# A change to a kernel

A Trainium2 kernel in Tile. Each change is traced through the code before it is run; then its result is given, and at the end why.

## The inputs

The reference program's inputs, by name, type and shape:

~~~text
x: float32 [4, 64, 64, 256]
L0_conv_in_w: float32 [256, 256]
L0_conv_in_b: float32 [256]
L0_conv_out_w: float32 [256, 256]
L0_conv_out_b: float32 [256]
L0_conv_off_w: float32 [256, 144]
L0_conv_off_b: float32 [144]
L0_conv_mask_w: float32 [256, 72]
L0_conv_mask_b: float32 [72]
L0_conv_dw_k: float32 [256, 1, 3, 3]
L0_conv_bn_g: float32 [256]
L0_conv_bn_b: float32 [256]
L0_conv_bn_m: float32 [256]
L0_conv_bn_v: float32 [256]
L1_attn_Wt: float32 [256, 32]
L1_attn_Wx: float32 [32, 256]
L1_attn_bh: float32 [32]
L1_attn_Wa: float32 [32, 1]
L1_attn_ba: float32 [1]
L1_ffn_attention_mask: float32 [8, 1, 1, 4096]
L1_ffn_wr: float32 [256, 1]
L1_ffn_br: float32 [1]
L1_ffn_w1: float32 [256, 1024]
L1_ffn_b1: float32 [1024]
L1_ffn_w2: float32 [1024, 256]
L1_ffn_b2: float32 [256]
~~~

## The kernel

This version passes the check below. Parts that the changes do not touch are left out, as marked.

~~~python
from contextlib import ExitStack
import concourse.bass as bass
import concourse.tile as tile
from concourse import mybir
from concourse._compat import with_exitstack
from concourse.masks import make_identity
F32 = mybir.dt.float32
I32 = mybir.dt.int32
AF = mybir.ActivationFunctionType
ALU = mybir.AluOpType
AX = mybir.AxisListType
PSUM = bass.MemoryType.PSUM
P = 128
NB, H, W, C = 4, 64, 64, 256
L = H * W
NT = L // P
CC = C // P
# ... lines 18 to 29 stand in the diff
NSEL = L // 2 - 1
NSORT = L // 2
@with_exitstack
# ... lines 33 to 45 stand in the diff
    y_d = scratch("y", [NSORT, C])
    const = ctx.enter_context(tc.tile_pool(name="const", bufs=1))
    def load_const(pool, name, shape, src):
        t = pool.tile(shape, F32, name=name)
        nc.sync.dma_start(out=t, in_=src)
        return t
    def load_columns(pool, name, src):
        n = src.shape[0] // P
        return load_const(pool, name, [P, n, 1], src.rearrange("(k p o) -> p k o", p=P, o=1))
    def load_rows(pool, name, src):
# ... lines 56 to 63 stand in the diff
        nc.vector.reciprocal(r, r)
        return r
    with ExitStack() as pa:
        ca = pa.enter_context(tc.tile_pool(name="ca", bufs=1))
        big = pa.enter_context(tc.tile_pool(name="big", bufs=1))
        ld = pa.enter_context(tc.tile_pool(name="ld", bufs=3))
        wk = pa.enter_context(tc.tile_pool(name="wk", bufs=2))
# ... lines 71 to 85 stand in the diff
        bnm = load_columns(ca, "bnm", a["L0_conv_bn_m"])
        bnv = load_columns(ca, "bnv", a["L0_conv_bn_v"])
        bns = inv_std(ca, bnv.rearrange("p k o -> p (k o)"), CC, "bns")
        nc.vector.tensor_mul(bns, bns, bng.rearrange("p k o -> p (k o)"))
        bnsh = ca.tile([P, CC], F32, name="bnsh")
        nc.vector.tensor_mul(bnsh, bns, bnm.rearrange("p k o -> p (k o)"))
        nc.vector.tensor_sub(bnsh, bnb.rearrange("p k o -> p (k o)"), bnsh)
        gavg = ca.tile([P, P // 8, 8], F32, name="gavg")
        nc.gpsimd.memset(gavg, 0.125)
        for base, sign in ((0, 1), (7, -1)):
            nc.gpsimd.affine_select(
# ... lines 97 to 118 stand in the diff
            st = sm.tile([P, CC, 8, 6], F32, tag="st", name="st")
            for s in range(8):
                xt = ld.tile([P, 4, C], F32, tag="xt", name="xt")
                nc.sync.dma_start(
                    out=xt, in_=x_d[n, s * 512 : (s + 1) * 512].rearrange("(t p) c -> p t c", p=P)
                )
                for k in range(CC):
                    pt = ps_t.tile([P, 4, P], F32, tag="pt", name="pt")
                    for t in range(4):
                        nc.tensor.transpose(pt[:, t, :], xt[:, t, k * P : (k + 1) * P], ident)
                    ptf = pt.rearrange("p t q -> p (t q)")
                    nc.vector.bn_stats(st[:, k, s, :], ptf)
                    nc.scalar.copy(
                        xn[:, k, 1 + 8 * s : 9 + 8 * s, 1 : 1 + W],
                        ptf.rearrange("p (r w) -> p r w", w=W),
                    )
            mv = sm.tile([P, CC, 2], F32, tag="mv", name="mv")
            for k in range(CC):
                nc.vector.bn_aggr(mv[:, k, :], st[:, k].rearrange("p s f -> p (s f)"))
            gavgf = gavg.rearrange("p a b -> p (a b)")
            pg = ps_g.tile([P, CC], F32, tag="pg", name="pg")
            nc.tensor.matmul(pg, gavgf, mv[:, :, 0], start=True, stop=True)
            gm = sm.tile([P, CC], F32, tag="gm", name="gm")
            nc.vector.tensor_copy(gm, pg)
            gv = sm.tile([P, CC], F32, tag="gv", name="gv")
            nc.vector.tensor_sub(gv, mv[:, :, 0], gm)
            nc.vector.tensor_mul(gv, gv, gv)
            nc.vector.tensor_add(gv, gv, mv[:, :, 1])
            pg2 = ps_g.tile([P, CC], F32, tag="pg", name="pg2")
            nc.tensor.matmul(pg2, gavgf, gv, start=True, stop=True)
            gr = inv_std(sm, pg2, CC, "gr")
            for k in range(CC):
                inner = xn[:, k, 1 : 1 + H, 1 : 1 + W]
                nc.vector.tensor_scalar(
                    inner, inner, gm[:, k : k + 1], gr[:, k : k + 1], ALU.subtract, ALU.mult
                )
            for s in range(8):
                for f in range(CC):
# ... lines 157 to 187 stand in the diff
                    acc = x1[:, k].rearrange("p (r w) -> p r w", w=W)
                    for tap in range(K2):
                        src = xn[:, k, 16 * s + tap // 3 : 16 * s + tap // 3 + 16, tap % 3 : tap % 3 + W]
                        if tap == 0:
                            nc.vector.tensor_scalar(acc, src, dwk[:, k, 0:1], None, ALU.mult)
                        else:
                            nc.vector.scalar_tensor_tensor(
                                acc, src, dwk[:, k, tap : tap + 1], acc, ALU.mult, ALU.add
                            )
# ... lines 197 to 265 stand in the diff
    b1 = load_columns(cb, "b1", a["L1_ffn_b1"])
    b2 = load_rows(cb, "b2", a["L1_ffn_b2"])
    wr = load_rows(cb, "wr", a["L1_ffn_wr"].rearrange("d o -> (d o)"))
    br = load_rows(cb, "br", a["L1_ffn_br"])
    ba = load_rows(cb, "ba", a["L1_attn_ba"])
    wt4 = cb.tile([P, CC, 4, U], F32, name="wt4")
    wx4 = cb.tile([P, CC, 4, U], F32, name="wx4")
    bh4 = cb.tile([P, 1], F32, name="bh4")
    wa4 = cb.tile([P, 1], F32, name="wa4")
    wxr = load_const(cb, "wxr", [U, C], a["L1_attn_Wx"])
    for j in range(4):
        nc.sync.dma_start(out=wt4[:, :, j, :], in_=a["L1_attn_Wt"].rearrange("(k p) u -> p k u", p=P))
        nc.sync.dma_start(
            out=bh4[U * j : U * (j + 1)], in_=a["L1_attn_bh"].rearrange("(u o) -> u o", o=1)
        )
        nc.sync.dma_start(out=wa4[U * j : U * (j + 1)], in_=a["L1_attn_Wa"])
    for k in range(CC):
        px = ps_t.tile([P, U], F32, tag="pt", name="px")
        nc.tensor.transpose(px, wxr[:, k * P : (k + 1) * P], ident[:U, :U])
        for j in range(4):
            nc.vector.tensor_copy(wx4[:, k, j, :], px)
    wsel = cb.tile([P, 8, U], F32, name="wsel")
    nc.gpsimd.memset(wsel, 1.0)
    for base, sign in ((0, 1), (U - 1, -1)):
        nc.gpsimd.affine_select(
            out=wsel, in_=wsel, compare_op=ALU.is_ge, fill=0.0, base=base,
            pattern=[[128 * sign, 8], [-U * sign, U]], channel_multiplier=sign,
        )
    nc.vector.tensor_scalar(wsel, wsel, wa4, None, ALU.mult)
    tri = cb.tile([P, P], F32, name="tri")
    nc.gpsimd.memset(tri, 1.0)
    nc.gpsimd.affine_select(
        out=tri, in_=tri, compare_op=ALU.is_gt, fill=0.0, base=0, pattern=[[-1, P]], channel_multiplier=1
# ... lines 299 to 354 stand in the diff
            nc.vector.tensor_scalar(
                v[:, i, :], v[:, i, :], mv[:, i, 0:1], r[:, i : i + 1], ALU.subtract, ALU.mult
            )
    def row_stats(mv, row):
        st = sb.tile([P, 6], F32, tag="st", name="st2")
        nc.vector.bn_stats(st, row)
        nc.vector.bn_aggr(mv, st)
    def load_tokens(v, src):
        for s in range(8):
            nc.sync.dma_start(
                out=v[:, 4 * s : 4 * s + 4, :],
                in_=src[s * 512 : (s + 1) * 512].rearrange("(t p) c -> p t c", p=P),
            )
    def transpose4(dst, src):
        for k in range(CC):
            pt = ps_t.tile([P, 4, P], F32, tag="pt", name="ptt")
            for t in range(4):
                nc.tensor.transpose(pt[:, t, :], src[:, t, k * P : (k + 1) * P], ident)
            nc.vector.tensor_copy(dst[:, k, :], pt.rearrange("p t q -> p (t q)"))
    def attention_prep(n):
        v = one.tile([P, NT, C], F32, tag="v", name="v")
        load_tokens(v, t_d[n])
        mv = two.tile([P, NT, 2], F32, tag="mv", name="mv1")
        for i in range(NT):
            row_stats(mv[:, i, :], v[:, i, :])
        normalise(v, mv)
# ... lines 381 to 387 stand in the diff
                nc.tensor.matmul(
                    pk, wx4[:, k].rearrange("p j u -> p (j u)"), vT[:, k, :],
                    start=(k == 0), stop=(k == CC - 1),
                )
            nc.scalar.copy(kT[:, s * 512 : (s + 1) * 512], pk)
            pq = ps_m.tile([P, 512], F32, tag="pm", name="pq")
            for k in range(CC):
                nc.tensor.matmul(
                    pq, wt4[:, k].rearrange("p j u -> p (j u)"), vT[:, k, :],
                    start=(k == 0), stop=(k == CC - 1),
                )
            pq4 = pq.rearrange("p (i j) -> p j i", j=4)
            for j in range(4):
                b = slice(U * j, U * (j + 1))
                nc.vector.tensor_scalar(
                    qb[b, s * P : (s + 1) * P], pq4[b, j, :], bh4[b], None, ALU.add
                )
        mv2 = two.tile([P, NT, 2], F32, tag="mv2", name="mv2")
        return v, kT, qb, mv2
    def attention_tile(n, i, v, kT, qb, mv2, beside):
        al = one.tile([P, L], F32, tag="al", name="al")
        mx = sb.tile([P, 8], F32, tag="mx", name="mx")
        for h in range(L // KH):
            pa = [ps_a.tile([P, 512], F32, tag=f"pa{c}", name=f"pa{c}") for c in range(4)]
            for s in range(8):
                if s % 4 == 1:
                    next(beside, None)
                for pair in ((0, 1), (2, 3)):
                    th = []
                    for cg in pair:
                        q = i * U + 8 * cg + s
                        t = thp.tile([P, KH], F32, tag="th", name="th")
                        nc.scalar.activation(
                            t, kT[:, h * KH : (h + 1) * KH], AF.Tanh, bias=qb[:, q : q + 1]
                        )
                        th.append(t)
                    for c in range(4):
                        for cg, t in zip(pair, th):
                            nc.tensor.matmul(
                                pa[c][U * cg : U * (cg + 1), :], wsel[:, s, :],
                                t[:, c * 512 : (c + 1) * 512], start=(s == 0), stop=(s == 7),
                            )
            for c in range(4):
                o = h * KH + c * 512
                nc.vector.tensor_scalar(
                    al[:, o : o + 512], pa[c], ba, None, ALU.add, ALU.max,
                    accum_out=mx[:, 4 * h + c : 4 * h + c + 1],
                )
        nm = sb.tile([P, 1], F32, tag="nm", name="nm")
        nc.vector.tensor_reduce(nm, mx, AX.X, ALU.max, negate=True)
        es = sb.tile([P, 1], F32, tag="es", name="es")
        nc.scalar.activation(al, al, AF.Exp, bias=nm, accum_out=es)
        nc.vector.reciprocal(es, es)
        pv = ps_m.tile([P, C], F32, tag="pm", name="pv")
        for b in range(8):
            pt = ps_t.tile([P, 4, P], F32, tag="pt", name="pe")
            for c in range(4):
                nc.tensor.transpose(pt[:, c, :], al[:, rows(4 * b + c)], ident)
            eT = sb.tile([P, 4, P], F32, tag="eT", name="eT")
            nc.vector.tensor_copy(eT, pt)
# ... lines 448 to 452 left out
        tr = sb.tile([P, C], F32, tag="tr", name="tr")
        nc.sync.dma_start(out=tr, in_=t_d[n][rows(i)])
        t2 = sb.tile([P, C], F32, tag="tt", name="t2")
        nc.vector.scalar_tensor_tensor(t2, pv, es, tr, ALU.mult, ALU.add)
        nc.sync.dma_start(out=t2_d[n][rows(i)], in_=t2)
        row_stats(mv2[:, i, :], t2)
    def feed_forward(n, mv2):
        v = one.tile([P, NT, C], F32, tag="v", name="v2")
        load_tokens(v, t2_d[n])
        normalise(v, mv2)
        wa = two.tile([P, NT], F32, tag="wa", name="wa")
        for i in range(NT):
            pr = sb.tile([P, C], F32, tag="tr", name="pr")
            nc.vector.scalar_tensor_tensor(
                pr, v[:, i, :], 1.0, wr, ALU.mult, ALU.mult, accum_out=wa[:, i : i + 1]
            )
        nc.vector.tensor_scalar(wa, wa, br, None, ALU.add)
        pw = ps_t.tile([NT, P], F32, tag="pt", name="pw")
        nc.tensor.transpose(pw, wa, ident)
        wro = two.tile([NT, P], F32, tag="wro", name="wro")
        nc.vector.tensor_copy(wro, pw)
        nc.sync.dma_start(out=wrow_d[n], in_=wro)
        wb = one.tile([P, L], F32, tag="al", name="wb")
        nc.sync.dma_start(out=wb, in_=wrow_d[n].rearrange("t p -> (t p)").partition_broadcast(P))
        junk = one.tile([P, L], F32, tag="kT", name="junk")
        cnt = two.tile([P, NT, 4], F32, tag="cnt", name="cnt")
        nc.vector.memset(cnt, 0.0)
        for i in range(NT):
            w_i = wa[:, i : i + 1]
            if i > 0:
                nc.vector.tensor_scalar(
                    junk[:, : i * P], wb[:, : i * P], w_i, None, ALU.is_ge, ALU.add,
                    accum_out=cnt[:, i, 0:1],
                )
            nc.vector.tensor_scalar(
                junk[:, i * P :], wb[:, i * P :], w_i, None, ALU.is_gt, ALU.add, accum_out=cnt[:, i, 1:2]
            )
            nc.vector.scalar_tensor_tensor(
                junk[:, rows(i)], wb[:, rows(i)], w_i, tri, ALU.is_equal, ALU.mult,
                accum_out=cnt[:, i, 2:3],
            )
        rank = two.tile([P, NT], F32, tag="rank", name="rank")
        nc.vector.tensor_reduce(rank, cnt, AX.X, ALU.add)
        ri = two.tile([P, NT], I32, tag="ri", name="ri")
        nc.vector.tensor_copy(ri, rank)
        for i in range(NT):
            nc.gpsimd.indirect_dma_start(
                out=sort_d[n], out_offset=bass.IndirectOffsetOnAxis(ap=ri[:, i : i + 1], axis=0),
                in_=v[:, i, :], in_offset=None,
            )
        rc = two.tile([P, NT], I32, tag="rc", name="rc")
# ... lines 504 to 514 stand in the diff
                ph = ps_m.tile([P, 512], F32, tag="pm", name="ph")
                for k in range(CC):
                    nc.tensor.matmul(ph, w1[:, k, rows(f)], xT[:, k, :], start=(k == 0), stop=(k == CC - 1))
                nc.scalar.activation(hT[:, f, :], ph, AF.Gelu_apprx_tanh, bias=b1[:, f, :])
            for t in range(4):
                py = ps_m.tile([P, C], F32, tag="pm", name="py")
                for f in range(FF // P):
                    nc.tensor.matmul(
                        py, hT[:, f, rows(t)], w2[:, f, :], start=(f == 0), stop=(f == FF // P - 1)
                    )
                ys = sb.tile([P, C], F32, tag="ys", name="ys")
                nc.vector.tensor_add(ys, py, b2)
                r0 = s * 512 + t * P
                m = min(P, NSEL - r0)
                nc.sync.dma_start(out=y_d[n][r0 : r0 + m], in_=ys[:m])
        for i in range(NT):
            yg = sb.tile([P, C], F32, tag="ys", name="yg")
            nc.gpsimd.indirect_dma_start(
                out=yg, out_offset=None, in_=y_d[n],
                in_offset=bass.IndirectOffsetOnAxis(ap=rc[:, i : i + 1], axis=0),
            )
            tr = sb.tile([P, C], F32, tag="tr", name="tr2")
            nc.sync.dma_start(out=tr, in_=t2_d[n][rows(i)])
# ... lines 538 to 548 stand in the diff
            pass
        feed_forward(n, state[-1])
_INS = [
    "x", "L0_conv_in_w", "L0_conv_in_b", "L0_conv_out_w", "L0_conv_out_b", "L0_conv_off_w",
    "L0_conv_off_b", "L0_conv_mask_w", "L0_conv_mask_b", "L0_conv_dw_k", "L0_conv_bn_g",
    "L0_conv_bn_b", "L0_conv_bn_m", "L0_conv_bn_v", "L1_attn_Wt", "L1_attn_Wx", "L1_attn_bh",
    "L1_attn_Wa", "L1_attn_ba", "L1_ffn_wr", "L1_ffn_br", "L1_ffn_w1", "L1_ffn_b1", "L1_ffn_w2",
    "L1_ffn_b2",
]
_OUTS = [((NB, H, W, C), "float32")]
def kernel(**inputs):
    import numpy as _np
    import concourse.bacc as _bacc
    import concourse.tile as _tile
    from concourse import mybir as _mybir
    from concourse.bass_utils import run_bass_kernel_spmd as _run
    nc = _bacc.Bacc("TRN2", target_bir_lowering=False, num_devices=1)
    arrays, args = {}, {}
# ... lines 567 to 580 left out
~~~

## The check

Each version is built for the chip and then run in the instruction-level simulator with its race detector on. The run must end, and the outputs must be finite and agree with the reference within bounds. A version can fail by a data race, a semaphore race, a deadlock, NaN or inf, wrong values, a read of memory that it has not written, or a refusal by the build. The simulator fills memory that was never written with NaN and refuses most reads of bytes that still belong to an earlier tile. Tile gives a tile its slot at its first write; tiles of one tag take their slots in the order in which the code first writes them, while other ready work may be reordered; a deadlock over slots is found when the kernel is built.

## Change 1, to the kernel above

~~~diff
--- before.py
+++ after.py
@@ -18,12 +18,14 @@
 G, K2 = 8, 9
 GP = G * K2
 CG = C // G
+GH = G // CC
 PITCH = 66
-TP = 67
-TROWS = 68
-TTILES = 35
-NPOS = TTILES * P
+MP = 68
+NPOS = MP * MP
 SLAB = 8
+WIN = 5
+ND = WIN * WIN
+CH = 1024
 U = 32
 KH = 2048
 FF = 1024
@@ -33,13 +35,15 @@
 def layers_kernel(ctx: ExitStack, tc: tile.TileContext, a, out: bass.AP):
     nc = tc.nc
     x_d = a["x"].rearrange("n h w c -> n (h w) c")
+    x_rows = a["x"].rearrange("n h w c -> (n h w) c")
     out_d = out.rearrange("n h w c -> n (h w) c")
     def scratch(name, shape, dtype=F32):
         return [nc.dram_tensor(f"{name}{n}", shape, dtype, kind="Internal").ap() for n in range(NB)]
-    tab_d = scratch("tab", [NPOS * G, 4 * CG])
-    idx_d = scratch("idx", [NT, P, GP], I32)
-    wgt_d = scratch("wgt", [NT, P, 4 * GP])
-    t_d = scratch("t", [L, C])
+    xp_d = scratch("xp", [CC, P, MP * MP])
+    tab_d = scratch("tab", [G * NPOS, 2 * CG])
+    raw_d = scratch("raw", [L, 3 * GP])
+    wt_d = scratch("wt", [CC, GH * ND, L])
+    t_d = scratch("t", [L + P, C])
     t2_d = scratch("t2", [L, C])
     wrow_d = scratch("wrow", [NT, P])
     sort_d = scratch("sort", [L, C])
@@ -56,8 +60,23 @@
         return load_const(pool, name, [P, src.shape[0]], src.partition_broadcast(P))
     ident = const.tile([P, P], F32, name="ident")
     make_identity(nc, ident)
+    perm = const.tile([P, CG, GH], F32, name="perm")
+    nc.vector.tensor_copy(perm, ident.rearrange("p (g e) -> p e g", g=GH))
+    permf = perm.rearrange("p e g -> p (e g)")
     eps5 = const.tile([P, 1], F32, name="eps5")
     nc.vector.memset(eps5, 1e-5)
+    one_c = const.tile([P, 1], F32, name="one_c")
+    nc.vector.memset(one_c, 1.0)
+    omax = const.tile([P, NB, NT], F32, name="omax")
+    txy = const.tile([P, 2, GP], F32, name="txy")
+    gi = const.tile([P, GP], F32, name="gi")
+    with tc.tile_pool(name="iot", bufs=1) as iot:
+        it = iot.tile([P, 3, GP], I32, name="it")
+        nc.gpsimd.iota(it[:, 0], pattern=[[0, G], [1, 3], [0, 3]], base=0, channel_multiplier=0)
+        nc.gpsimd.iota(it[:, 1], pattern=[[0, 3 * G], [1, 3]], base=0, channel_multiplier=0)
+        nc.gpsimd.iota(it[:, 2], pattern=[[NPOS, G], [0, K2]], base=MP + 1, channel_multiplier=0)
+        nc.vector.tensor_copy(txy, it[:, 0:2])
+        nc.vector.tensor_copy(gi, it[:, 2])
     def inv_std(pool, var, n, tag):
         r = pool.tile([P, n], F32, tag=tag, name=tag)
         nc.scalar.activation(r, var, AF.Sqrt, bias=eps5)
@@ -71,15 +90,32 @@
         w1p = pa.enter_context(tc.tile_pool(name="w1p", bufs=1))
         sm = pa.enter_context(tc.tile_pool(name="sm", bufs=2))
         ps_t = pa.enter_context(tc.tile_pool(name="ps_t", bufs=3, space=PSUM))
-        ps_m = pa.enter_context(tc.tile_pool(name="ps_m", bufs=3, space=PSUM))
+        ps_m = pa.enter_context(tc.tile_pool(name="ps_m", bufs=4, space=PSUM))
         ps_g = pa.enter_context(tc.tile_pool(name="ps_g", bufs=1, space=PSUM))
         inw = load_const(ca, "inw", [P, CC, C], a["L0_conv_in_w"].rearrange("(k p) f -> p k f", p=P))
+        inwp = ca.tile([P, CC, CC, CG, GH], F32, name="inwp")
+        for k in range(CC):
+            nc.vector.tensor_copy(inwp[:, k], inw[:, k].rearrange("p (f g e) -> p f e g", f=CC, g=GH))
         inb = load_columns(ca, "inb", a["L0_conv_in_b"])
+        inbp = ca.tile([P, CC], F32, name="inbp")
+        pb = ps_g.tile([P, CC], F32, tag="pg", name="pb")
+        nc.tensor.matmul(pb, permf, inb.rearrange("p k o -> p (k o)"), start=True, stop=True)
+        nc.vector.tensor_copy(inbp, pb)
+        womr = ca.tile([P, CC, 2 * GP], F32, name="womr")
+        nc.sync.dma_start(out=womr, in_=a["L0_conv_off_w"].rearrange("(k p) f -> p k f", p=P))
         wom = ca.tile([P, CC, 3 * GP], F32, name="wom")
-        nc.sync.dma_start(out=wom[:, :, : 2 * GP], in_=a["L0_conv_off_w"].rearrange("(k p) f -> p k f", p=P))
         nc.sync.dma_start(out=wom[:, :, 2 * GP :], in_=a["L0_conv_mask_w"].rearrange("(k p) f -> p k f", p=P))
-        offb = load_rows(ca, "offb", a["L0_conv_off_b"])
-        maskb = load_rows(ca, "maskb", a["L0_conv_mask_b"])
+        for k in range(CC):
+            nc.vector.tensor_copy(
+                wom[:, k, : 2 * GP].rearrange("p (o s) -> p o s", o=2),
+                womr[:, k].rearrange("p (s o) -> p o s", o=2),
+            )
+        ombr = load_rows(ca, "ombr", a["L0_conv_off_b"])
+        omb = ca.tile([P, 1, 3 * GP], F32, name="omb")
+        nc.sync.dma_start(out=omb[:, 0, 2 * GP :], in_=a["L0_conv_mask_b"].partition_broadcast(P))
+        nc.vector.tensor_copy(
+            omb[:, 0, : 2 * GP].rearrange("p (o s) -> p o s", o=2), ombr.rearrange("p (s o) -> p o s", o=2)
+        )
         dwk = load_const(ca, "dwk", [P, CC, K2], a["L0_conv_dw_k"].rearrange("(k p) o i j -> p k (o i j)", p=P))
         bng = load_columns(ca, "bng", a["L0_conv_bn_g"])
         bnb = load_columns(ca, "bnb", a["L0_conv_bn_b"])
@@ -97,22 +133,8 @@
                 out=gavg, in_=gavg, compare_op=ALU.is_ge, fill=0.0, base=base,
                 pattern=[[-8 * sign, P // 8], [0, 8]], channel_multiplier=sign,
             )
-        cbase = ca.tile([P, 2, SLAB, GP], F32, name="cbase")
-        ib = ca.tile([P, SLAB, GP], I32, name="ib")
-        for xy, pattern, mult, shift in (
-            (0, [[0, SLAB * G], [1, 3], [0, 3]], 1, -64.0),
-            (1, [[2, SLAB], [0, 3 * G], [1, 3]], 0, 1.0),
-        ):
-            nc.gpsimd.iota(ib, pattern=pattern, base=0, channel_multiplier=mult)
-            nc.vector.tensor_copy(cbase[:, xy], ib)
-            nc.vector.tensor_scalar(cbase[64:, xy], cbase[64:, xy], shift, None, ALU.add)
-            ob = offb.rearrange("p (s o) -> p o s", o=2)[:, xy : xy + 1, :]
-            nc.vector.tensor_tensor(cbase[:, xy], cbase[:, xy], ob.to_broadcast([P, SLAB, GP]), ALU.add)
-        gi = ca.tile([P, SLAB, GP], F32, name="gi")
-        nc.gpsimd.iota(ib, pattern=[[0, SLAB], [1, G], [0, K2]], base=0, channel_multiplier=0)
-        nc.vector.tensor_copy(gi, ib)
         xn = big.tile([P, CC, PITCH, PITCH], F32, name="xn")
-        xp = big.tile([P, CC, TROWS, TP], F32, name="xp")
+        xp = big.tile([P, CC, MP, MP], F32, name="xp")
         nc.vector.memset(xn, 0.0)
         nc.gpsimd.memset(xp, 0.0)
         for n in range(NB):
@@ -157,31 +179,28 @@
                     pm = ps_m.tile([P, 8, W], F32, tag="pm", name="pm")
                     for k in range(CC):
                         nc.tensor.matmul(
-                            pm, inw[:, k, f * P : (f + 1) * P],
+                            pm, inwp[:, k, f].rearrange("p e g -> p (e g)"),
                             xn[:, k, 1 + 8 * s : 9 + 8 * s, 1 : 1 + W],
                             start=(k == 0), stop=(k == CC - 1),
                         )
                     nc.scalar.activation(
-                        xp[:, f, 1 + 8 * s : 9 + 8 * s, 1 : 1 + W], pm, AF.Identity, bias=inb[:, f, :]
+                        xp[:, f, 2 + 8 * s : 10 + 8 * s, 2 : 2 + W], pm, AF.Identity, bias=inbp[:, f : f + 1]
                     )
-            for tt in range(TTILES):
-                tb = ld.tile([P, G, 4, CG], F32, tag="tb", name="tb")
+            for f in range(CC):
+                nc.sync.dma_start(out=xp_d[n][f], in_=xp[:, f].rearrange("p r w -> p (r w)"))
+            tabw = tab_d[n].rearrange("(g q) (c e) -> c q g e", g=G, c=2)
+            for o in range(0, NPOS, P):
+                m = min(P, NPOS - o)
+                pt = ps_t.tile([P, CC, P], F32, tag="pt", name="ptc")
                 for f in range(CC):
-                    flat = xp[:, f].rearrange("p r w -> p (r w)")
-                    pt = ps_t.tile([P, 4, P], F32, tag="pt", name="ptc")
-                    for c in range(4):
-                        o = tt * P + (c // 2) * TP + c % 2
-                        nc.tensor.transpose(pt[:, c, :], flat[:, o : o + P], ident)
-                    src = pt.rearrange("p c (g e) -> p g c e", e=CG)
-                    dst = tb[:, f * (G // CC) : (f + 1) * (G // CC)]
-                    if f == 0:
-                        nc.scalar.copy(dst, src)
-                    else:
-                        nc.vector.tensor_copy(dst, src)
-                nc.sync.dma_start(
-                    out=tab_d[n][tt * P * G : (tt + 1) * P * G].rearrange("(p g) e -> p (g e)", g=G),
-                    in_=tb.rearrange("p g c e -> p (g c e)"),
-                )
+                    nc.tensor.transpose(pt[:m, f, :], xp[:, f].rearrange("p r w -> p (r w)")[:, o : o + m], ident)
+                tb = ld.tile([P, CC, GH, CG], F32, tag="tb", name="tb")
+                nc.scalar.copy(tb[:m], pt[:m].rearrange("p f (e g) -> p f g e", g=GH))
+                tbe = tb.rearrange("p f g e -> p (f g) e")
+                nc.sync.dma_start(out=tabw[0, o : o + m], in_=tbe[:m])
+                b = 1 if o == 0 else 0
+                nc.sync.dma_start(out=tabw[1, o + b - 1 : o + m - 1], in_=tbe[b:m])
+            nc.sync.dma_start(out=tabw[1, NPOS - 1 :], in_=tbe[m - 1 : m])
             for s in range(NT // SLAB):
                 x1 = wk.tile([P, CC, SLAB * P], F32, tag="x1", name="x1")
                 for k in range(CC):
@@ -197,69 +216,75 @@
                     nc.scalar.activation(
                         x1[:, k], x1[:, k], AF.Silu, bias=bnsh[:, k : k + 1], scale=bns[:, k : k + 1]
                     )
-                pos = w1p.tile([P, 2, SLAB, GP], F32, tag="pos", name="pos")
-                msk = w1p.tile([P, SLAB, GP], F32, tag="msk", name="msk")
-                for t in range(SLAB):
-                    po = ps_m.tile([P, 3 * GP], F32, tag="pm", name="po")
-                    for k in range(CC):
-                        nc.tensor.matmul(
-                            po, x1[:, k, t * P : (t + 1) * P], wom[:, k, :],
-                            start=(k == 0), stop=(k == CC - 1),
-                        )
+                raw = wk.tile([P, SLAB, 3 * GP], F32, tag="raw", name="raw")
+                for t in range(0, SLAB, 2):
+                    po = ps_m.tile([P, 2, 3 * GP], F32, tag="pm", name="po")
+                    for j in range(2):
+                        for k in range(CC):
+                            nc.tensor.matmul(
+                                po[:, j, :], x1[:, k, (t + j) * P : (t + j + 1) * P], wom[:, k, :],
+                                start=(k == 0), stop=(k == CC - 1),
+                            )
                     nc.vector.tensor_tensor(
-                        pos[:, :, t, :], po[:, : 2 * GP].rearrange("p (s o) -> p o s", o=2),
-                        cbase[:, :, t, :], ALU.add,
+                        raw[:, t : t + 2, :], po, omb.to_broadcast([P, 2, 3 * GP]), ALU.add
                     )
-                    nc.vector.tensor_tensor(msk[:, t, :], po[:, 2 * GP :], maskb, ALU.add)
-                m3 = msk.rearrange("p t (g k) -> p (t g) k", k=K2)
-                red = sm.tile([P, SLAB * G, 1], F32, tag="red", name="red")
-                rbc = red.to_broadcast([P, SLAB * G, K2])
+                m3 = raw[:, :, 2 * GP :].rearrange("p t (g k) -> p t g k", k=K2)
+                red = sm.tile([P, SLAB, G, 1], F32, tag="red", name="red")
+                rbc = red.to_broadcast([P, SLAB, G, K2])
                 nc.vector.tensor_reduce(red, m3, AX.X, ALU.max)
                 nc.vector.tensor_tensor(m3, m3, rbc, ALU.subtract)
                 nc.scalar.activation(m3, m3, AF.Exp)
                 nc.vector.tensor_reduce(red, m3, AX.X, ALU.add)
                 nc.vector.reciprocal(red, red)
                 nc.vector.tensor_tensor(m3, m3, rbc, ALU.mult)
-                posf = pos.rearrange("p o t s -> p (o t s)")
-                nc.vector.tensor_scalar(pos[:, 0], pos[:, 0], 0.0, 65.0, ALU.max, ALU.min)
-                nc.vector.tensor_scalar(pos[:, 1], pos[:, 1], 16.0 * s, 0.0, ALU.add, ALU.max)
-                nc.vector.tensor_scalar(pos[:, 1], pos[:, 1], 65.0, None, ALU.min)
-                ti = w1p.tile([P, 2 * SLAB * GP], I32, tag="ti", name="ti")
-                fl = w1p.tile([P, 2, SLAB, GP], F32, tag="fl", name="fl")
-                flf = fl.rearrange("p o t s -> p (o t s)")
-                gt = w1p.tile([P, 2 * SLAB * GP], F32, tag="gt", name="gt")
-                nc.vector.tensor_copy(ti, posf)
-                nc.vector.tensor_copy(flf, ti)
-                nc.vector.tensor_tensor(gt, flf, posf, ALU.is_gt)
-                nc.vector.tensor_sub(flf, flf, gt)
-                nc.vector.tensor_sub(posf, posf, flf)
-                ix = wk.tile([P, SLAB, GP], I32, tag="ix", name="ix")
-                nc.vector.scalar_tensor_tensor(fl[:, 0], fl[:, 0], float(G), gi, ALU.mult, ALU.add)
-                nc.vector.scalar_tensor_tensor(ix, fl[:, 1], float(TP * G), fl[:, 0], ALU.mult, ALU.add)
                 nc.sync.dma_start(
-                    out=idx_d[n][s * SLAB : (s + 1) * SLAB].rearrange("t p j -> p t j"), in_=ix
-                )
-                wg = wk.tile([P, SLAB, GP, 4], F32, tag="wg", name="wg")
-                g3 = gt.rearrange("p (o t s) -> p o t s", o=2, t=SLAB)
-                nc.vector.tensor_mul(g3[:, 1], msk, pos[:, 1])
-                nc.vector.tensor_sub(g3[:, 0], msk, g3[:, 1])
-                for dy in range(2):
-                    nc.vector.tensor_mul(wg[:, :, :, 2 * dy + 1], g3[:, dy], pos[:, 0])
-                    nc.vector.tensor_sub(wg[:, :, :, 2 * dy], g3[:, dy], wg[:, :, :, 2 * dy + 1])
-                nc.sync.dma_start(
-                    out=wgt_d[n][s * SLAB : (s + 1) * SLAB].rearrange("t p j -> p t j"),
-                    in_=wg.rearrange("p t s c -> p t (s c)"),
-                )
+                    out=raw_d[n][s * SLAB * P : (s + 1) * SLAB * P].rearrange("(t p) j -> p t j", p=P), in_=raw
+                )
+                off = raw[:, :, : 2 * GP]
+                hat = w1p.tile([P, 3, SLAB, 2 * GP], F32, tag="hat", name="hat")
+                nc.scalar.activation(hat[:, 0], off, AF.Relu, scale=-1.0)
+                nc.scalar.activation(hat[:, 2], off, AF.Relu)
+                ab = w1p.tile([P, SLAB, 2 * GP], F32, tag="ab", name="ab")
+                nc.scalar.activation(ab, off, AF.Abs)
+                nc.scalar.activation(hat[:, 1], ab, AF.Identity, scale=-1.0, bias=one_c)
+                nc.vector.tensor_reduce(omax[:, n, s * SLAB : (s + 1) * SLAB], ab, AX.X, ALU.max)
+                w5 = wk.tile([P, SLAB * G, WIN, WIN], F32, tag="w5", name="w5")
+                nc.gpsimd.memset(w5, 0.0)
+                for ey in range(3):
+                    my = w1p.tile([P, SLAB, GP], F32, tag="my", name="my", bufs=2)
+                    nc.vector.tensor_mul(my, raw[:, :, 2 * GP :], hat[:, ey, :, GP:])
+                    for ex in range(3):
+                        mxy = w1p.tile([P, SLAB, GP], F32, tag="mxy", name="mxy", bufs=2)
+                        nc.vector.tensor_mul(mxy, my, hat[:, ex, :, :GP])
+                        blk = w5[:, :, ex : ex + 3, ey : ey + 3]
+                        nc.vector.tensor_tensor(
+                            blk, blk, mxy.rearrange("p t (g i j) -> p (t g) i j", i=3, j=3), ALU.add
+                        )
+                w5t = w5.rearrange("p (t f g) i j -> p t f (g i j)", t=SLAB, f=CC)
+                for t in range(0, SLAB, 4):
+                    for f in range(CC):
+                        pt = ps_t.tile([P, 4, P], F32, tag="pt", name="ptw")
+                        for j in range(4):
+                            nc.tensor.transpose(pt[: GH * ND, j, :], w5t[:, t + j, f, :], ident)
+                        wT = ld.tile([P, 512], F32, tag="wT", name="wT")
+                        nc.scalar.copy(wT[: GH * ND], pt[: GH * ND].rearrange("p t q -> p (t q)"))
+                        o = (s * SLAB + t) * P
+                        nc.sync.dma_start(out=wt_d[n][f, :, o : o + 512], in_=wT[: GH * ND])
     cb = ctx.enter_context(tc.tile_pool(name="cb", bufs=1))
     one = ctx.enter_context(tc.tile_pool(name="one", bufs=1))
     two = ctx.enter_context(tc.tile_pool(name="two", bufs=2))
-    gat = ctx.enter_context(tc.tile_pool(name="gat", bufs=3))
+    dn = ctx.enter_context(tc.tile_pool(name="dn", bufs=1))
     thp = ctx.enter_context(tc.tile_pool(name="thp", bufs=4))
-    sb = ctx.enter_context(tc.tile_pool(name="sb", bufs=3))
+    sb = ctx.enter_context(tc.tile_pool(name="sb", bufs=2))
     ps_a = ctx.enter_context(tc.tile_pool(name="ps_a", bufs=1, space=PSUM))
     ps_t = ctx.enter_context(tc.tile_pool(name="ps_t2", bufs=2, space=PSUM))
     ps_m = ctx.enter_context(tc.tile_pool(name="ps_m2", bufs=2, space=PSUM))
     outw = load_const(cb, "outw", [P, CC, C], a["L0_conv_out_w"].rearrange("(k p) f -> p k f", p=P))
+    outwp = cb.tile([P, CC, C], F32, name="outwp")
+    for k in range(CC):
+        pw = ps_m.tile([P, C], F32, tag="pm", name="pow")
+        nc.tensor.matmul(pw, permf, outw[:, k, :], start=True, stop=True)
+        nc.vector.tensor_copy(outwp[:, k, :], pw)
     outb = load_rows(cb, "outb", a["L0_conv_out_b"])
     w1 = load_const(cb, "w1", [P, CC, FF], a["L1_ffn_w1"].rearrange("(k p) f -> p k f", p=P))
     w2 = load_const(cb, "w2", [P, FF // P, C], a["L1_ffn_w2"].rearrange("(k p) f -> p k f", p=P))
@@ -299,56 +324,196 @@
     )
     zero = cb.tile([1, C], F32, name="zero")
     nc.vector.memset(zero, 0.0)
+    below = cb.tile([P, P], F32, name="below")
+    nc.gpsimd.memset(below, 1.0)
+    nc.gpsimd.affine_select(
+        out=below, in_=below, compare_op=ALU.is_gt, fill=0.0, base=0, pattern=[[1, P]], channel_multiplier=-1
+    )
+    ones = cb.tile([P, P], F32, name="ones")
+    nc.vector.memset(ones, 1.0)
+    tok = cb.tile([P, NT, 2], F32, name="tok")
+    slotr = cb.tile([P, P], F32, name="slotr")
+    spare = cb.tile([P, 1], F32, name="spare")
+    part = cb.tile([P, 1], I32, name="part")
+    with tc.tile_pool(name="iot2", bufs=1) as iot:
+        it = iot.tile([P, NT], I32, name="it2")
+        nc.gpsimd.iota(it, pattern=[[P, NT]], base=0, channel_multiplier=1)
+        nc.vector.memset(tok, 1.0)
+        nc.vector.tensor_copy(tok[:, :, 0], it)
+        it3 = iot.tile([P, P], I32, name="it3")
+        nc.gpsimd.iota(it3, pattern=[[1, P]], base=0, channel_multiplier=0)
+        nc.vector.tensor_copy(slotr, it3)
+        nc.gpsimd.iota(part, pattern=[[0, 1]], base=0, channel_multiplier=1)
+        nc.vector.tensor_copy(spare, part)
+        nc.vector.tensor_scalar(spare, spare, float(L), None, ALU.add)
     def rows(i):
         return slice(i * P, (i + 1) * P)
-    def sample_image(n):
-        def blend(i, q, ga, wg, so):
-            gf = ga.rearrange("p s c e -> p (s c) e")
-            wv = wg[:, q * 2 * K2 : (q + 1) * 2 * K2, :].rearrange("p s (c o) -> p (s c) o", o=1)
-            tc.keep_in_program_order(
-                nc.vector.tensor_tensor(gf, gf, wv.to_broadcast([P, 8 * K2, CG]), ALU.mult)
-            )
+    def list_tokens(n):
+        fl = two.tile([P, NT], F32, tag="fl", name="fl")
+        nc.vector.tensor_scalar(fl, omax[:, n, :], 1.0, None, ALU.is_gt)
+        pp = ps_m.tile([P, 2, NT], F32, tag="pm", name="pp")
+        nc.tensor.matmul(pp[:, 0, :], below, fl, start=True, stop=True)
+        nc.tensor.matmul(pp[:, 1, :], ones, fl, start=True, stop=True)
+        before = [two.tile([P, NT], F32, tag=f"bf{i}", name=f"bf{i}") for i in range(2)]
+        nc.vector.tensor_copy(before[0], pp[:, 1, :])
+        for i in range(5):
+            w = 1 << i
+            nc.vector.tensor_copy(before[1][:, :w], before[0][:, :w])
+            nc.vector.tensor_add(before[1][:, w:], before[0][:, w:], before[0][:, : NT - w])
+            before.reverse()
+        cnt = two.tile([P, 1], I32, tag="cnt_i", name="cnt_i")
+        nc.vector.tensor_copy(cnt, before[0][:, NT - 1 :])
+        sl = before[1]
+        nc.vector.tensor_sub(sl, before[0], pp[:, 1, :])
+        nc.vector.tensor_add(sl, sl, pp[:, 0, :])
+        nc.vector.tensor_scalar(sl, sl, 1.0, None, ALU.add)
+        nc.vector.tensor_mul(sl, sl, fl)
+        nc.vector.tensor_scalar(sl, sl, -1.0, None, ALU.add)
+        pl = ps_m.tile([P, 2], F32, tag="pm", name="pl")
+        for i in range(NT):
+            oh = sb.tile([P, P], F32, tag="oh", name="oh")
+            nc.vector.tensor_scalar(oh, slotr, sl[:, i : i + 1], None, ALU.is_equal)
+            nc.tensor.matmul(pl, oh, tok[:, i, :], start=(i == 0), stop=(i == NT - 1))
+        ls = two.tile([P, 2], F32, tag="ls", name="ls")
+        nc.vector.tensor_copy(ls, pl)
+        uf = two.tile([P, 1], F32, tag="uf", name="uf")
+        nc.vector.tensor_mul(uf, ls[:, 1:2], spare)
+        nc.vector.tensor_sub(uf, spare, uf)
+        nc.vector.tensor_add(uf, uf, ls[:, 0:1])
+        return uf, cnt
+    def exact_rows(n, uf, name):
+        ui = two.tile([P, 1], I32, tag="ui", name="ui")
+        nc.vector.tensor_copy(ui, uf)
+        rf = two.tile([P, 1], F32, tag="rf", name="rf")
+        nc.vector.tensor_scalar(rf, uf, float(L - 1), None, ALU.min)
+        ri = two.tile([P, 4], I32, tag="rii", name="rii")
+        nc.vector.tensor_copy(ri[:, 0:1], rf)
+        nc.vector.tensor_scalar(rf, rf, float(n * L), None, ALU.add)
+        nc.vector.tensor_copy(ri[:, 1:2], rf)
+        nc.vector.tensor_scalar(ri[:, 2:3], ri[:, 0:1], W - 1, None, ALU.bitwise_and)
+        nc.vector.tensor_scalar(ri[:, 3:4], ri[:, 0:1], 6, None, ALU.logical_shift_right)
+        hw = two.tile([P, 2], F32, tag="hw", name="hw")
+        nc.vector.tensor_copy(hw, ri[:, 2:4])
+        rw = dn.tile([P, 3 * GP], F32, tag="rw", name="rw")
+        nc.gpsimd.indirect_dma_start(
+            out=rw, out_offset=None, in_=raw_d[n],
+            in_offset=bass.IndirectOffsetOnAxis(ap=ri[:, 0:1], axis=0),
+        )
+        xr = sb.tile([P, C], F32, tag="xr", name="xre")
+        nc.gpsimd.indirect_dma_start(
+            out=xr, out_offset=None, in_=x_rows,
+            in_offset=bass.IndirectOffsetOnAxis(ap=ri[:, 1:2], axis=0),
+        )
+        pos = dn.tile([P, 2, GP], F32, tag="pos", name="pos")
+        for o in range(2):
+            nc.vector.scalar_tensor_tensor(
+                pos[:, o], rw[:, o * GP : (o + 1) * GP], hw[:, o : o + 1], txy[:, o], ALU.add, ALU.add
+            )
+        nc.vector.tensor_scalar(pos, pos, 0.0, 65.0, ALU.max, ALU.min)
+        ti = dn.tile([P, 2, GP], I32, tag="tii", name="tii")
+        fl = dn.tile([P, 2, GP], F32, tag="flo", name="flo")
+        gt = dn.tile([P, 2, GP], F32, tag="gtt", name="gtt")
+        nc.vector.tensor_copy(ti, pos)
+        nc.vector.tensor_copy(fl, ti)
+        nc.vector.tensor_tensor(gt, fl, pos, ALU.is_gt)
+        nc.vector.tensor_sub(fl, fl, gt)
+        nc.vector.tensor_sub(pos, pos, fl)
+        nc.vector.scalar_tensor_tensor(gt[:, 0], fl[:, 1], float(MP), fl[:, 0], ALU.mult, ALU.add)
+        nc.vector.tensor_add(gt[:, 0], gt[:, 0], gi)
+        nc.vector.tensor_scalar(gt[:, 1], gt[:, 0], float(MP), None, ALU.add)
+        nc.vector.tensor_copy(ti, gt)
+        wg = dn.tile([P, GP, 2, 2], F32, tag="wg", name="wg")
+        nc.vector.tensor_mul(fl[:, 1], rw[:, 2 * GP :], pos[:, 1])
+        nc.vector.tensor_sub(fl[:, 0], rw[:, 2 * GP :], fl[:, 1])
+        for dy in range(2):
+            nc.vector.tensor_mul(wg[:, :, dy, 1], fl[:, dy], pos[:, 0])
+            nc.vector.tensor_sub(wg[:, :, dy, 0], fl[:, dy], wg[:, :, dy, 1])
+        so = dn.tile([P, G, CG], F32, tag="so", name="so")
+        for g in range(G):
+            ga = dn.tile([P, K2, 2, 2, CG], F32, tag="ga", name="ga", bufs=2)
+            for s in range(K2):
+                for dy in range(2):
+                    nc.gpsimd.indirect_dma_start(
+                        out=ga[:, s, dy].rearrange("p c e -> p (c e)"), out_offset=None, in_=tab_d[n],
+                        in_offset=bass.IndirectOffsetOnAxis(
+                            ap=ti[:, dy, g * K2 + s : g * K2 + s + 1], axis=0
+                        ),
+                    )
+            gf = ga.rearrange("p s r c e -> p (s r c) e")
+            wv = wg[:, g * K2 : (g + 1) * K2].rearrange("p s r (c o) -> p (s r c) o", o=1)
+            nc.vector.tensor_tensor(gf, gf, wv.to_broadcast([P, 4 * K2, CG]), ALU.mult)
             nc.vector.tensor_reduce(
-                so[:, 2 * q : 2 * q + 2, :], ga.rearrange("p (g s) c e -> p g e (s c)", g=2), AX.X, ALU.add
-            )
-            if q == G // 2 - 1:
-                project(i, so)
-        def project(i, so):
-            xt = sb.tile([P, C], F32, tag="xr", name="xr")
-            nc.sync.dma_start(out=xt, in_=x_d[n, rows(i)])
-            pt = ps_t.tile([P, CC, P], F32, tag="pt", name="pso")
-            sof = so.rearrange("p g e -> p (g e)")
-            for k in range(CC):
-                nc.tensor.transpose(pt[:, k, :], sof[:, k * P : (k + 1) * P], ident)
-            sT = sb.tile([P, CC, P], F32, tag="sT", name="sT")
-            nc.vector.tensor_copy(sT, pt)
-            pm = ps_m.tile([P, C], F32, tag="pm", name="pmo")
-            for k in range(CC):
-                nc.tensor.matmul(pm, sT[:, k, :], outw[:, k, :], start=(k == 0), stop=(k == CC - 1))
-            nc.vector.tensor_add(xt, xt, outb)
-            tt = sb.tile([P, C], F32, tag="tt", name="tt")
-            nc.vector.tensor_add(tt, pm, xt)
-            nc.sync.dma_start(out=t_d[n][rows(i)], in_=tt)
-        last = None
-        for i in range(NT):
-            ix = sb.tile([P, GP], I32, tag="ix", name="ixl")
-            nc.sync.dma_start(out=ix, in_=idx_d[n][i])
-            wg = sb.tile([P, GP, 4], F32, tag="wg", name="wgl")
-            nc.sync.dma_start(out=wg.rearrange("p s c -> p (s c)"), in_=wgt_d[n][i])
-            so = sb.tile([P, G, CG], F32, tag="so", name="so")
-            for q in range(G // 2):
-                ga = gat.tile([P, 2 * K2, 4, CG], F32, tag="ga", name="ga")
-                for s in range(2 * K2):
-                    j = q * 2 * K2 + s
-                    nc.gpsimd.indirect_dma_start(
-                        out=ga[:, s].rearrange("p c e -> p (c e)"), out_offset=None, in_=tab_d[n],
-                        in_offset=bass.IndirectOffsetOnAxis(ap=ix[:, j : j + 1], axis=0),
+                so[:, g : g + 1, :].rearrange("p g e -> p (g e)"),
+                ga.rearrange("p s r c e -> p e (s r c)"), AX.X, ALU.add,
+            )
+        pt = ps_t.tile([P, CC, P], F32, tag="pt", name="pso")
+        sof = so.rearrange("p g e -> p (g e)")
+        for k in range(CC):
+            nc.tensor.transpose(pt[:, k, :], sof[:, k * P : (k + 1) * P], ident)
+        sT = dn.tile([P, CC, P], F32, tag="sT", name="sT")
+        nc.vector.tensor_copy(sT, pt)
+        return ui, project([sT[:, k, :] for k in range(CC)], outw, xr)
+    def project(sT, weights, xr):
+        pm = ps_m.tile([P, C], F32, tag="pm", name="pmo")
+        for k in range(CC):
+            nc.tensor.matmul(pm, sT[k], weights[:, k, :], start=(k == 0), stop=(k == CC - 1))
+        nc.vector.tensor_add(xr, xr, outb)
+        tt = sb.tile([P, C], F32, tag="tt", name="tt")
+        nc.vector.tensor_add(tt, pm, xr)
+        return tt
+    def put_rows(n, ui, tt):
+        nc.gpsimd.indirect_dma_start(
+            out=t_d[n], out_offset=bass.IndirectOffsetOnAxis(ap=ui, axis=0), in_=tt, in_offset=None
+        )
+    def sample_image(n, state):
+        uf, cnt = list_tokens(n)
+        state[n] = cnt
+        yield
+        exact = exact_rows(n, uf, "l")
+        yield
+        for c in range(L // CH):
+            ac = dn.tile([P, CC, CH], F32, tag="ac", name="ac")
+            for f in range(CC):
+                xs = dn.tile([P, CH // W + 4, MP], F32, tag="xs2", name="xs2", bufs=2)
+                o = c * (CH // W) * MP
+                nc.sync.dma_start(
+                    out=xs.rearrange("p r w -> p (r w)"), in_=xp_d[n][f, :, o : o + (CH // W + 4) * MP]
+                )
+                for d in range(ND):
+                    wb = dn.tile([P, CH], F32, tag="wb", name="wb", bufs=3)
+                    nc.sync.dma_start(
+                        out=wb, in_=wt_d[n][f, d : GH * ND : ND, c * CH : (c + 1) * CH].partition_broadcast(CG)
                     )
-                if last is not None:
-                    blend(*last)
-                last = (i, q, ga, wg, so)
-                yield
-        blend(*last)
+                    src = xs[:, d % WIN : d % WIN + CH // W, d // WIN : d // WIN + W]
+                    if d == 0:
+                        pr = ac[:, f, :]
+                    else:
+                        prt = dn.tile([P, CH], F32, tag="prd", name="prd", bufs=2)
+                        pr = prt
+                    nc.vector.tensor_tensor(
+                        pr.rearrange("p (r w) -> p r w", w=W), src, wb.rearrange("p (r w) -> p r w", w=W),
+                        ALU.mult,
+                    )
+                    if d > 0:
+                        nc.vector.tensor_add(ac[:, f, :], ac[:, f, :], pr)
+                    if d % 2 == 1:
+                        yield
+            for i in range(CH // P):
+                xr = sb.tile([P, C], F32, tag="xr", name="xr")
+                g = c * (CH // P) + i
+                nc.sync.dma_start(out=xr, in_=x_d[n, rows(g)])
+                tt = project([ac[:, k, rows(i)] for k in range(CC)], outwp, xr)
+                nc.sync.dma_start(out=t_d[n][rows(g)], in_=tt)
+            yield
+        put_rows(n, *exact)
+    def sample_any(n, state):
+        num = nc.values_load(state[n][0:1, 0:1], min_val=0, max_val=L)
+        with tc.If(num > P):
+            cur = two.tile([P, 1], F32, tag="cur", name="cur")
+            nc.vector.tensor_copy(cur, part)
+            with tc.For_i(0, NT, 1):
+                put_rows(n, *exact_rows(n, cur, "a"))
+                nc.vector.tensor_scalar(cur, cur, float(P), None, ALU.add)
     def normalise(v, mv):
         r = inv_std(two, mv[:, :, 1], NT, "lnr")
         for i in range(NT):
@@ -381,7 +546,7 @@
         kT = one.tile([P, L], F32, tag="kT", name="kT")
         qb = one.tile([P, L // 4], F32, tag="qb", name="qb")
         for s in range(8):
-            vT = two.tile([P, CC, 512], F32, tag="vT", name="vT")
+            vT = dn.tile([P, CC, 512], F32, tag="wb", name="vT", bufs=3)
             transpose4(vT, v[:, 4 * s : 4 * s + 4, :])
             pk = ps_m.tile([P, 512], F32, tag="pm", name="pk")
             for k in range(CC):
@@ -504,11 +669,11 @@
         nc.vector.tensor_scalar(rc, rank, float(NSEL), None, ALU.min)
         nc.sync.dma_start(out=y_d[n][NSEL : NSEL + 1], in_=zero)
         for s in range(NSORT // 512):
-            xs = two.tile([P, 4, C], F32, tag="xs", name="xs")
+            xs = dn.tile([P, 4, C], F32, tag="prd", name="xs", bufs=2)
             nc.sync.dma_start(
                 out=xs, in_=sort_d[n][s * 512 : (s + 1) * 512].rearrange("(t p) c -> p t c", p=P)
             )
-            xT = two.tile([P, CC, 512], F32, tag="vT", name="xT")
+            xT = dn.tile([P, CC, 512], F32, tag="wb", name="xT", bufs=3)
             transpose4(xT, xs)
             hT = one.tile([P, FF // P, 512], F32, tag="al", name="hT")
             for f in range(FF // P):
@@ -538,11 +703,13 @@
             nc.vector.scalar_tensor_tensor(yg, yg, wa[:, i : i + 1], v[:, i, :], ALU.mult, ALU.add)
             nc.vector.tensor_add(yg, yg, tr)
             nc.sync.dma_start(out=out_d[n, rows(i)], in_=yg)
-    for _ in sample_image(0):
+    large = {}
+    for _ in sample_image(0, large):
         pass
     for n in range(NB):
+        sample_any(n, large)
         state = attention_prep(n)
-        beside = sample_image(n + 1) if n + 1 < NB else iter(())
+        beside = sample_image(n + 1, large) if n + 1 < NB else iter(())
         for i in range(NT):
             attention_tile(n, i, *state, beside)
         for _ in beside:
~~~

### Trace

1. Hunks in order.
- Constants: `MP = 68`, `NPOS = 4624`, `WIN`, `ND = 25`, `CH = 1024`.
- DRAM: `xp_d`, new `tab_d`, `raw_d`, `wt_d`, and `t_d` with P extra rows.
- `const`: `perm`, `one_c`, `omax`, `txy`, `gi`.
- Phase A setup: `inwp`, `inbp`, reordered `wom`/`omb`; `ps_m` goes to 4 banks.
- Image loop: permuted `xp`, two-pixel table, paired `po`, softmax in `raw`, `hat`, `w5`, `wT`.
- Phase B: `dn` replaces `gat`, `sb` goes to 2; `outwp`, `below`, `ones`, `tok`, `slotr`, `spare`, `part`.
- Samplers: `list_tokens`, `exact_rows`, `project`, `put_rows`, dense `sample_image`, `sample_any` with `tc.If` and `tc.For_i`.
- Tags: `vT`, `xT` move to `wb`, `xs` to `prd`; the driver calls `sample_any`.

2. Permutation. `perm[:, e, g]` copies identity column g*32+e, so `matmul(pb, permf, ...)` puts channel g*32+e at partition e*4+g. `inwp` orders its columns as `f e g`, and `outwp` permutes rows with the same `permf`. The table copy `"p f (e g) -> p f g e"` restores channel order, which matches plain `outw` in the exact path. These agree.

3. Table. For o=0, `tabw[1, 0:127]` takes `tbe[1:128]`; for o=128, `tabw[1, 127:255]` takes `tbe[0:128]`; the last trip is o=4608, m=16 and writes rows 4607..4622. The line after the loop writes row 4623 from `tbe[15:16]`. Every row and both halves are written, and only `tb[:m]` is read. The largest exact index within a group is 65+65*68+69+68 = 4622, inside 4624.

4. Phase A PSUM. Pools take 3+4+1 = 8 banks. `po` is 2*216*4 = 1728 bytes, one bank. Its j=1 group starts after the j=0 group has stopped. The Trainium skill's PSUM page says a new first matmul clears bits, not data, so the finished j=0 sums survive.

5. Dense weights. For tap (i,j) and hat (ex,ey), `w5[:, :, ex : ex + 3, ey : ey + 3]` adds at (i+ex, j+ey). The image sits at offset 2 in `xp`, so tap x lies at column w+i+ex. The reader uses rows `d % WIN` and columns `d // WIN`, which is y then x, as stored. Could clamping at 0 and 65 differ? Past those edges both forms see only zero padding. Operands have at most three free dimensions ([64,3,3]), and `w5` is memset first.

6. `wt_d` has 100 rows, g*25+d. `wt_d[n][f, d : GH * ND : ND, ...]` has rows d, d+25, d+50, d+75, so shape [4,1024]. `partition_broadcast(CG)` gives 32 copies of it, 128*1024 elements in e-then-g order, the order of partition e*4+g. The destination `wb` is [128,1024], a 2-D shape. Is a [32,4,1024] source accepted? The order and element count match; whether the builder compares ranks is not in the printed lines. This stays a residual risk.

7. `list_tokens`. `below[p,j]` is 1 where j>p, so `pp[:, 0]` is the count above in the column; `pp[:, 1]` is the column total. Doubling with w = 1,2,4,8,16 gives an inclusive prefix over 32 columns, and after five reversals `before[0]` holds it. `sl` becomes exclusive prefix plus rank, or -1 if unflagged. One-hot matmuls place token and 1 in the slot; unused slots get `spare`, p+4096, inside the 4224 rows of `t_d`. Destinations are unique, as the DMA page requires. With more than 128 flagged, `sample_any` redoes every row.

8. `exact_rows`. `rf` is clamped to 4095, so unused slots read written rows of `raw_d`. Column is token & 63 and row is token >> 6, on int32 operands. `txy` row 0 varies with the first tap index, as the removed `cbase` did. The weights per dy and dx multiply the two halves of each gathered row; `ga` is fully filled by 18 gathers per group.

9. Slot suspicion: `exact` keeps a `tt` tile of `sb` (2 slots) until `put_rows` at the end, while 32 dense `tt` tiles and the attention `t2` tiles use the same tag. `put_rows` must follow the dense writes of `t_d[n]`. Would strict rotation of slots deadlock? The third `tt` would need the held slot. The allocator takes slots from a free pool, so the one other slot is released after each store and serves the next tile. No cycle follows. `ui` in `two` has two slots, and no other `ui` is made while one is held. `sample_any(n)` runs only after `sample_image(n)` is exhausted and before the next begins.

10. Other shared tags. `wb` tiles and `vT`/`xT` are 4096 bytes each; `prd` and `xs` also. Each is consumed before the next need, and prep and feed-forward run with no generator in progress. Yields per image: 2+4*(24+1) = 102, against 32*4 = 128 `next` calls, with a drain loop after.

11. Phase B space per partition, in bytes: `const` 2464; `cb` 31200 (`w1`, `w2` 16384; `outw`, `outwp` 4096; the rest 10720); `one` 32768+16384+4096+16384 = 69632; `two` 2*2816 = 5632; `dn` 55136 (`ga` 9216, `ac` 8192, `xs2` 10880, `wb` 12288, `prd` 8192, the rest 6368); `thp` 32768; `sb` 2*6784 = 13568. The sum is 210400; `iot2` adds 640 for a time, giving 211040. The SBUF page gives about 208 KiB usable, 212992. It fits by under 2 KiB. PSUM is 4+2+2 = 8 banks. Phase A's big users (`xn` 34848, `xp` 36992, `wk` 43008, `w1p` 27648, `ld` 21504) stay far below.

12. Control flow. `values_load` reads `cnt`, written by `tensor_copy(cnt, before[0][:, NT - 1 :])`, the same total on all partitions. Inside `For_i`, `cur` is read by `exact_rows` and then raised by 128; trip 0 covers rows 0..127, trip 16 rows 2048..2175, and trip 31 rows 3968..4095. `cur` is initialised inside the `If`. Dependencies are Tile's, and the back edge is a full barrier. Nothing allocated in the branch is read after it.

13. DRAM order. `put_rows` writes `t_d[n]` after all dense rows, and `load_tokens(v, t_d[n])` comes after `sample_any(n)`; dependencies follow accesses. The spare rows are never read.

14. Weighing: no certain fault was found. The riskiest new access is the long-held `tt` of `exact`, closed by free-pool allocation and by `put_rows(n, *exact)` coming last. The residual risks are the rank of the `wb` broadcast, the tight SBUF total and the new `If`/`For_i`, all of which would most likely show as a build refusal. The forecast is a pass.

Verdict before the run: it passes the check (chance of passing: 69 in 100).

### Result

The version passed the check. It also gave the right result on a Trainium2 chip.

## Why change 1 passed

A near version was refused by the build:

~~~text
ValueError: Not enough space for pool "thp" with 32 kb per partition, max_allocated=0 in MemoryType.SB. There was 27.625 kb per partition left
  Pool allocated at kernel.py:276
  line 744, in kernel: layers_kernel(tc, args, outs[0])
~~~

From that version to this one:

~~~diff
--- before.py
+++ after.py
@@ -201,4 +201,5 @@
                 b = 1 if o == 0 else 0
                 nc.sync.dma_start(out=tabw[1, o + b - 1 : o + m - 1], in_=tbe[b:m])
+            nc.sync.dma_start(out=tabw[1, NPOS - 1 :], in_=tbe[m - 1 : m])
             for s in range(NT // SLAB):
                 x1 = wk.tile([P, CC, SLAB * P], F32, tag="x1", name="x1")
@@ -480,5 +481,5 @@
                 )
                 for d in range(ND):
-                    wb = dn.tile([P, CH], F32, tag="wb", name="wb", bufs=4)
+                    wb = dn.tile([P, CH], F32, tag="wb", name="wb", bufs=3)
                     nc.sync.dma_start(
                         out=wb, in_=wt_d[n][f, d : GH * ND : ND, c * CH : (c + 1) * CH].partition_broadcast(CG)
@@ -546,5 +547,5 @@
         qb = one.tile([P, L // 4], F32, tag="qb", name="qb")
         for s in range(8):
-            vT = two.tile([P, CC, 512], F32, tag="vT", name="vT")
+            vT = dn.tile([P, CC, 512], F32, tag="wb", name="vT", bufs=3)
             transpose4(vT, v[:, 4 * s : 4 * s + 4, :])
             pk = ps_m.tile([P, 512], F32, tag="pm", name="pk")
@@ -669,9 +670,9 @@
         nc.sync.dma_start(out=y_d[n][NSEL : NSEL + 1], in_=zero)
         for s in range(NSORT // 512):
-            xs = two.tile([P, 4, C], F32, tag="xs", name="xs")
+            xs = dn.tile([P, 4, C], F32, tag="prd", name="xs", bufs=2)
             nc.sync.dma_start(
                 out=xs, in_=sort_d[n][s * 512 : (s + 1) * 512].rearrange("(t p) c -> p t c", p=P)
             )
-            xT = two.tile([P, CC, 512], F32, tag="vT", name="xT")
+            xT = dn.tile([P, CC, 512], F32, tag="wb", name="xT", bufs=3)
             transpose4(xT, xs)
             hT = one.tile([P, FF // P, 512], F32, tag="al", name="hT")
~~~

The easiest break was SBUF space in the second phase, where `const`, `cb`, `one`, `two`, `dn`, `thp` and `sb` are open together. The near version's message decides it: `thp` asks for 32 KiB per partition and 27.625 KiB was left, short by 4.375 KiB, with `sb` still to come.

Three differences free 20 KiB ahead of `thp`. `wb` with `bufs=3` saves one 4096-byte slot. Moving `vT` and `xT` from `two` to tag `wb` removes two such slots, and moving `xs` to tag `prd` removes two more. That leaves 47.625 KiB. `thp` takes 32, the printed `sb` tags 13568 bytes (13.25 KiB) and `iot2` 640 bytes, so 1792 bytes remain. By this count all three savings are needed: the whole shortfall is 18.25 KiB, and the two larger ones give 16.

Sharing the tags is safe because tiles of a tag share slots, all are 4096 bytes, and `attention_prep` and `feed_forward` run while no sampler generator is in progress: `beside` is created after prep and drained before `feed_forward`. The rule that a pool must fit what is left comes from the message; the shared-slot rule governs the tag moves.

The trace in hindsight. Step 11 decided it, and step 10 supplied the safe sharing. Its pools up to `dn` recount to 164064 bytes; with the 47.625 KiB (48768) derived from the message's 27.625 the implied limit is 212832, 160 below the 212992 used, so "under 2 KiB" holds either way.

Step 6 left open whether the broadcast source of `wb` is accepted by rank, and step 9 assumed that a held `tt` leaves the other slot free to serve later tiles; the pass settles that this version builds and runs with both. The `sb` total rests on printed tags, with lines 448 to 452 left out. How many tokens the check's data flag, and so whether the `tc.If` branch ran, is not shown.

To carry over. When a change adds slots to pools that stay open together, add every tag times its bufs in bytes, in opening order. Where tags are merged to fit, count each slot at the size of the tag's largest tile, and check that the sharers in use at the same time need no more than `bufs` slots.
